# A change to a kernel

A Trainium2 kernel in raw Bass. Each change is traced through the code before it is run; then its result is given, and at the end why.

## The inputs

The reference program's inputs, by name, type and shape:

~~~text
x: float32 [16, 128, 256]
ctx_1024: float32 [16, 128, 256]
mask_Bx1xSxS2_ff0: float32 [16, 1, 128, 128]
L0_xattn_sa_ln_g: float32 [256]
L0_xattn_sa_ln_b: float32 [256]
L0_xattn_sa_in_w: float32 [768, 256]
L0_xattn_sa_in_b: float32 [768]
L0_xattn_sa_out_w: float32 [256, 256]
L0_xattn_sa_out_b: float32 [256]
L0_xattn_ca_q_ln_g: float32 [256]
L0_xattn_ca_q_ln_b: float32 [256]
L0_xattn_ca_kv_ln_g: float32 [256]
L0_xattn_ca_kv_ln_b: float32 [256]
L0_xattn_ca_in_w: float32 [768, 256]
L0_xattn_ca_in_b: float32 [768]
L0_xattn_ca_out_w: float32 [256, 256]
L0_xattn_ca_out_b: float32 [256]
L0_xattn_moe_ln_g: float32 [256]
L0_xattn_moe_ln_b: float32 [256]
L0_xattn_router_w: float32 [8, 256]
L0_xattn_router_b: float32 [8]
L0_xattn_e_fc1_w: float32 [8, 1024, 256]
L0_xattn_e_fc1_b: float32 [8, 1024]
L0_xattn_e_fc2_w: float32 [8, 256, 1024]
L0_xattn_e_fc2_b: float32 [8, 256]
L1_xattn_in_proj_w: float32 [768, 256]
L1_xattn_in_proj_b: float32 [768]
L1_xattn_out_w: float32 [256, 256]
L1_xattn_out_b: float32 [256]
L1_xattn_score_w: float32 [1, 256]
L1_xattn_score_b: float32 [1]
L2_xattn_ln1_w: float32 [256]
L2_xattn_ln2_w: float32 [256]
L2_xattn_Wq: float32 [256, 1024]
L2_xattn_Wk: float32 [256, 256]
L2_xattn_Wv: float32 [256, 256]
L2_xattn_Wo: float32 [1024, 256]
L2_xattn_Wgate: float32 [256, 1024]
L2_xattn_Wup: float32 [256, 1024]
L2_xattn_Wdown: float32 [1024, 256]
L3_xattn_Wq: float32 [256, 256]
L3_xattn_bq: float32 [256]
L3_xattn_Wk: float32 [256, 256]
L3_xattn_bk: float32 [256]
L3_xattn_Wv: float32 [256, 256]
L3_xattn_bv: float32 [256]
L3_xattn_Wo: float32 [256, 256]
L3_xattn_bo: float32 [256]
L3_xattn_ln_gamma: float32 [256]
L3_xattn_ln_beta: float32 [256]
~~~

## The kernel

This version passes the check below. Parts that the changes do not touch are left out, as marked.

~~~python
from contextlib import ExitStack
import numpy as np
import concourse.bass as bass
from concourse import mybir
F32 = mybir.dt.float32
ALU = mybir.AluOpType
ACT = mybir.ActivationFunctionType
AX = mybir.AxisListType.X
P = 128
B = 16
D = 256
C = D // P
GB = 4
G = B // GB
NT = GB * P
H = 16
DH = D // H
# ... lines 18 to 31 left out
R = 32
# ... lines 33 to 38 left out
def build(nc, A, out):
    with ExitStack() as ctx:
        def sb(name, shape, dt=F32):
            return ctx.enter_context(nc.sbuf_tensor(name, shape, dt))
        def sem(name):
            return ctx.enter_context(nc.semaphore(name))
# ... lines 45 to 60 left out
        before = shape_c[:, 8:8 + P]
        ranks = shape_c[:, 8 + P:8 + P + R]
        ebefore = shape_c[:, 8 + P + R:8 + P + R + E * E].rearrange("p (e f) -> p e f", e=E)
        steps = shape_c[:, 8 + P + R + E * E:8 + P + R + E * E + NSTEP]
        block_ids = shape_c[:, 8 + P + R + E * E + NSTEP:8 + P + R + E * E + NSTEP + NBLK]
# ... lines 66 to 69 left out
        head_rows = by_shape[:, -6:-4]
        head_scale = by_shape[:, -4:-2]
        spare_row = by_shape[:, -2:]
# ... lines 73 to 79 stand in the diff
        st = sb("st", [P, 2, GB, 6])
        mv = sb("mv", [P, 2, GB, 2])
        ve = sb("ve", [P, 2, GB])
        rstd = sb("rstd", [P, 2, GB])
        mx = sb("mx", [P, 2, H])
        psum = sb("psum", [P, 2, H])
        rden = sb("rden", [P, 2, H])
        small = sb("small", [P, 64])
        pick_gate = sb("pick_gate", [P, 2, B])
        pick_row = sb("pick_row", [P, 2, B], mybir.dt.int32)
        pick_now = sb("pick_now", [P, 2, GB], mybir.dt.int32)
# ... lines 91 to 100 left out
        def view(at, shape):
            n = int(np.prod(shape))
            assert at + n <= W, (at, n)
            v = reg[:, at:at + n]
            if len(shape) == 1:
                return v
            names = "abcdefgh"[:len(shape)]
            return v.rearrange(f"p ({' '.join(names)}) -> p {' '.join(names)}",
                               **{k: s for k, s in zip(names[:-1], shape)})
# ... lines 110 to 117 left out
        VA = view(17408, [GB, H, 2 * DH])
# ... lines 119 to 121 left out
        VP = view(8192, [2, GB, H, 2 * DH])
        PT2 = view(12288, [2, 4, 2, C, P])
        xn_a = view(16384, [GB, D])
        cn_a = view(17408, [GB, D])
        hT_a = view(18432, [C, NT])
        cT_a = view(19456, [C, NT])
        oT_a = view(20480, [2, C, 2 * P])
# ... lines 129 to 134 stand in the diff
        gatT = view(12928, [P])
        yo = view(13056, [D])
        xsT = view(20480, [C, P])
        q1T = view(20736, [C, P])
        junk = view(20992, [D])
# ... lines 140 to 163 left out
        scores4 = ctx.enter_context(nc.psum_tensor("scores4", [P, 4, 512], F32))
        banks = [scores4[:, i, :] for i in range(4)]
        banks += [ctx.enter_context(nc.psum_tensor(f"bank{i}", [P, 512], F32)) for i in range(4, 8)]
        S = banks[0:4]
        T = banks[4:6]
        Q = banks[6:8]
# ... lines 170 to 172 left out
        ld_pick = [sem(f"ld_pick{b}") for b in range(B)]
        up_in = [sem("up_in0"), sem("up_in1")]
        rows_in = [sem("rows_in0"), sem("rows_in1")]
# ... lines 176 to 182 stand in the diff
        def end_turn():
            nc.all_engine_barrier(sems_to_clear=turn_sems)
        def col(name, c):
# ... lines 186 to 192 left out
        def chained(eng, s):
            n = [0]
            def link(ins):
                n[0] += 1
# ... lines 197 to 203 stand in the diff
                    .then_inc(ld_x[g], 16)
                if g == 0:
                    sp.dma_start(w_sa[:], A["w_sa"].rearrange("(c p) n -> p c n", p=P)).then_inc(ld["sa"], 16)
# ... lines 207 to 211 left out
        def make_constants(pool):
            nc.gpsimd.memset(ident[:], 0.0).then_inc(M["const"], 1)
            nc.gpsimd.memset(ones[:], 1.0).then_inc(M["const"], 1)
            nc.gpsimd.memset(nhalf[:], -0.5).then_inc(M["const"], 1)
# ... lines 216 to 225 stand in the diff
                sp.dma_start(t[:], A["w_" + n].rearrange("(c p) n -> p c n", p=P)).then_inc(ld[n], 16)
            sp.wait_ge(M["ids_ok"], 1)
            for a in range(ID_PARTS):
# ... lines 229 to 234 left out
        def store_routed(sp, q):
            sp.wait_ge(M["rows_ok"], 2 * q + 2)
# ... lines 237 to 259 left out
        later = w_sa_flat[:, 1152:1152 + P]
        routed_T = view(l2w + 6144, [4, C, 2 * P])
# ... lines 262 to 267 stand in the diff
            FIRST, LAST = -AHEAD, N + 2
            LATE = 27
# ... lines 270 to 346 left out
            def rows_of(r):
                return slice(32 * r, 32 * r + 32)
            first_program = not cross(0)
            with nc.Block(no_gpsimd_drain=True) as block:
                @block.tensor
                def _(pe):
# ... lines 353 to 375 left out
                    def scores(b):
                        for s in range(2):
                            for c in range(C):
                                for r in range(4):
                                    ins = nc.tensor.matmul(S[r][:, (2 * s + c) * P:(2 * s + c + 1) * P],
                                                           Qs[rows_of(r), (b // GB) % 2, s, c, batch(b)],
                                                           Ks[rows_of(r), (b // GB) % 2, s, c, batch(b)],
                                                           start=True, stop=True)
                        ins.then_inc(M["s_full"], 1)
                    def scores_turned(b):
                        for s in range(2):
                            for c in range(C):
                                for r in range(4):
                                    ins = nc.tensor.matmul(S[r][:, (2 * s + c) * P:(2 * s + c + 1) * P],
                                                           Ks[rows_of(r), (b // GB) % 2, s, c, batch(b)],
                                                           Qs[rows_of(r), (b // GB) % 2, s, c, batch(b)],
# ... lines 392 to 407 stand in the diff
                        pe.wait_ge(M["o_ok"], 2 * p + 2)
                        w = stages[2 * p // B]["w"]
                        for jj in range(2):
                            for c in range(C):
                                ins = nc.tensor.matmul(bank[:, jj * D:(jj + 1) * D], oT_a[:, p % 2, c, jj * P:(jj + 1) * P],
# ... lines 413 to 423 left out
                    def value_bias(k, bank, done):
                        for n in stages[k]["loads"]:
                            pe.wait_ge(ld[n], 16)
                        pe.wait_ge(M["bv_ok"], C * (k + 1))
# ... lines 428 to 443 left out
                    if first_program:
                        pe.wait_ge(M["const"], N_CONST)
                    value_bias(0, banks[4], M["row_full"])
                    for t in range(-5, END):
                        g, phase = group_at(t)
                        if 0 <= t + 1 < N:
# ... lines 450 to 452 left out
                            if t >= 1:
                                pe.wait_ge(M["p_ok"], t)
                            scores(t + 1)
                        if g < NG:
                            if t >= 0:
                                pe.wait_ge(M["sub_ok"], t + 1)
# ... lines 459 to 473 left out
                        if 0 <= t - 1 < N:
                            pe.wait_ge(M["p_ok"], t)
                            if t - 1 == 0:
# ... lines 477 to 483 stand in the diff
                            products(t - 1)
                        if g < NG:
                            if phase == 0:
                                turn("hx1", g, x_rows, M["hx_ok"], GB * (g + 1))
# ... lines 488 to 498 left out
                        if 0 <= t < N:
                            pe.wait_ge(M["sub_ok"], t + 1)
                            if t + 1 < N:
                                pe.wait_ge(M["max_ok"], t + 2)
                            else:
                                pe.wait_ge(M["p_ok"], t)
                            scores_turned(t)
                        if 0 <= t + 1 < N:
                            pe.wait_ge(M["max_ok"], t + 2)
                            if last_in_a(t) > 0:
                                pe.wait_ge(M["a_free"], last_in_a(t))
                            for c in range(C):
                                ins = nc.tensor.transpose(banks[6][:, c * P:(c + 1) * P], mxpad[:, c * P:(c + 1) * P], ident[:])
                            ins.then_inc(M["mt_full"], 1)
# ... lines 513 to 530 left out
                def _(act):
# ... lines 532 to 544 left out
                    def by_parity(name, g, dst, scale, bias):
                        bank = await_job(act, (name, g))
                        m = int(name[1])
                        for s in range(2):
                            ins = nc.scalar.activation(dst[:, g % 2, s, m, :], bank[:, :], ACT.Identity,
                                                       scale=scale[:, s:s + 1], bias=bias[:, s, m:m + 1])
# ... lines 551 to 568 left out
                    act.wait_ge(M["bias_ok"], 2 * len(stages))
                    for t in range(-5, END):
                        g, phase = group_at(t - 1)
                        if t > -5 and g < NG:
# ... lines 573 to 578 left out
                            if phase == 3:
                                if g < 2:
                                    act.wait_ge(M["pad_ok"], g + 1)
# ... lines 582 to 587 left out
                        if g < NG:
# ... lines 589 to 594 left out
                            if phase == 2:
                                keys("k0", g)
                            if phase == 3:
# ... lines 598 to 603 stand in the diff
                                ins = nc.scalar.activation(PT2[:, t % 2, 2 * half:2 * half + 2, :, :, :].rearrange("p r s c q -> p (r s c q)"),
                                                           scores4[:, 2 * half:2 * half + 2, :].rearrange("p r n -> p (r n)"), ACT.Exp)
                            ins.then_inc(M["p_ok"], 1)
# ... lines 607 to 612 left out
                def _(pool):
                    link = chained(pool, M["pchain"])
                    n_stats = 0
                    if first_program:
                        make_constants(pool)
                        pool.wait_ge(M["const"], N_CONST)
                    for g in range(NG):
                        norms = 2 if stage_of(g)["kv"] == "norm" else 1
                        n_stats += norms * GB
                        pool.wait_ge(M["stats"], n_stats)
                        for k in range(norms):
# ... lines 624 to 629 left out
                            if g == 0:
                                pool.sem_inc(M["rstd_ok"], 1)
# ... lines 632 to 636 left out
                        if g % G == 0:
                            pool.wait_ge(M["row_ok"], g // G + 1)
                        for j in range(GB):
                            x = xres[:, (g % G) * GB + j, :]
                            pool.wait_ge(M["hx_ok"], GB * g + j + 1)
                            nc.gpsimd.tensor_tensor(x, x, out_bias[:, g // G, :], ALU.add).then_inc(M["biased"], 1)
# ... lines 643 to 657 left out
                def _(dve):
                    link = chained(dve, M["chain"])
                    def row_stats(n):
# ... lines 661 to 663 left out
                        if g > 0 and j == 0:
                            dve.wait_ge(M["hx_ok"], GB * g)
                            if norms == 2 and stage_of(g - 1)["kv"] == "norm":
                                dve.wait_ge(M["hc_ok"], GB * (g % G))
# ... lines 668 to 676 left out
                        nc.vector.bn_aggr(mv[:, 0, j, :], st[:, 0, j, :]).then_inc(M["stats"], 1)
                        if norms == 2:
                            nc.vector.bn_aggr(mv[:, 1, j, :], st[:, 1, j, :]).then_inc(M["stats"], 1)
# ... lines 680 to 687 left out
                    for t in range(FIRST, END + 1):
                        if 0 <= t + 1 < N:
                            b = t + 1
                            dve.wait_ge(M["s_full"], b + 1)
# ... lines 692 to 696 left out
                            ins.then_inc(M["max_ok"], 1)
                        if t == 2 and len(stages) > 1:
                            bank = await_job(dve, ("bias", 1))
                            nc.vector.tensor_tensor(out_bias[:, 1, :], bank[:, 0:D], row(stages[1]["ob"]), ALU.add)\
                                .then_inc(M["row_ok"], 1)
                            dve.wait_ge(M["row_ok"], 2)
                            dve.sem_inc(free(("bias", 1)), 1)
                        if pair_out(t - 1) is not None:
                            p = pair_out(t - 1)
                            bank = await_job(dve, ("y", p))
                            dve.wait_ge(M["biased"], 2 * p + 2)
                            x2 = xres[:, 2 * p % B:2 * p % B + 2, :]
                            nc.vector.tensor_tensor(x2, bank[:, :].rearrange("p (j d) -> p j d", j=2), x2, ALU.add)\
                                .then_inc(free(("y", p)), 1)
# ... lines 711 to 720 stand in the diff
                            b = t + 1
                            dve.wait_ge(M["mt_full"], b + 1)
                            for s in range(2):
                                q = Qs[:, (b // GB) % 2, s, :, batch(b)]
                                ins = nc.vector.scalar_tensor_tensor(
                                    out=q, in0=banks[6][:, 0:2 * P].rearrange("p (c q) -> p c q", c=C),
                                    scalar=spare_row[:, s:s + 1], in1=q, op0=ALU.mult, op1=ALU.add)
                            ins.then_inc(M["sub_ok"], 1)
                        if t + AHEAD < N:
                            row_stats(t + AHEAD)
                        if t == FIRST + GB - 1:
                            if first_program:
                                dve.wait_ge(ld["small"], 16 * 8)
                                dve.wait_ge(M["const"], N_CONST)
                            for k, stage in enumerate(stages):
                                for c in range(C):
                                    nc.vector.tensor_scalar(bv_cols[k][:, c * P:(c + 1) * P], ones[:, :], col(stage["bv"], c), None,
                                                            ALU.mult).then_inc(M["bv_ok"], 1)
                                q0, k0 = COLS.index(stage["bq"]) * 2, COLS.index(stage["bk"]) * 2
                                for s in range(2):
                                    nc.vector.tensor_scalar(qk_bias[:, 2 * k, s, :], cols[:, q0:q0 + C], head_rows[:, s:s + 1], None,
                                                            ALU.mult)
                                    nc.vector.tensor_scalar(qk_bias[:, 2 * k + 1, s, :], cols[:, k0:k0 + C], head_scale[:, s:s + 1],
                                                            spare_row[:, s:s + 1], ALU.mult, ALU.add).then_inc(M["bias_ok"], 1)
                            dve.wait_ge(M["rstd_ok"], 1)
                            for j in range(GB):
# ... lines 747 to 754 stand in the diff
                                nc.vector.tensor_copy(token_ids[:, :, :, :].rearrange("p b s k -> p (b s k)"),
                                                      own_ids.rearrange("p b s k -> p (b s k)")).then_inc(M["ids_ok"], 1)
                            dve.wait_ge(M["row_full"], 1)
                            nc.vector.tensor_tensor(out_bias[:, 0, :], banks[4][:, 0:D], row(stages[0]["ob"]), ALU.add)\
                                .then_inc(M["row_ok"], 1)
                        if router is not None and t == B + 2:
                            router.token_biases()
                        for q in routed("stats", t):
                            await_moved(dve, ("y", B // 2 + q))
                            router.stats(dve, link, q)
# ... lines 765 to 817 left out
        class Router:
# ... lines 819 to 831 left out
            def stats(self, dve, link, q):
# ... lines 833 to 844 left out
            def late_rstd(self, pool, link, q):
                self.deviations(pool, link, q)
                pool.sem_inc(M["late_rstd"], 1)
# ... lines 848 to 862 left out
            def affine(self, act, bank, q):
                for c in range(C):
                    ins = nc.scalar.activation(routed_T[:, q % 4, c, :], bank[:, 2 * c * P:2 * (c + 1) * P], ACT.Identity,
                                               scale=col("me_g", c), bias=col("me_b", c))
# ... lines 867 to 953 left out
                nc.vector.tensor_scalar(block_expert[:, :], block_at, E - 1.0, None, ALU.min).then_inc(M["tables"], 1)
# ... lines 955 to 959 left out
                nc.vector.tensor_scalar(block_row[:, :], finished, float(P), None, ALU.mult).then_inc(M["tables"], 1)
# ... lines 961 to 997 left out
            def keys_ahead_moved(self, act):
                act.wait_ge(M["tok_qk_ok"], 2)
                for g in range(2):
# ... lines 1001 to 1004 left out
                    for m in range(C):
                        act.wait_ge(M["kv_full"], n + 3 + m)
                        for s in range(2):
                            ins = nc.scalar.activation(tok_K[g][:, s, m, :], S[(n + 2 + m) % 4][:, :], ACT.Identity,
                                                       scale=head_scale[:, s:s + 1], bias=qk_bias[:, 1, s, m:m + 1])
# ... lines 1010 to 1024 left out
                nc.vector.tensor_tensor(gl1, logit, top.unsqueeze(2).to_broadcast([P, B, E]), ALU.subtract).then_inc(M["shifted"], 1)
# ... lines 1026 to 1030 left out
        tok_V = view(8192, [3, GB, H, 2 * DH])
# ... lines 1032 to 1037 left out
        earlier = view(12464, [E, E])
# ... lines 1039 to 1061 left out
        tok_P = w_sa_flat.rearrange("p (r s c q) -> p r s c q", r=4, s=2, c=C)
# ... lines 1063 to 1066 left out
        gat = view(20736, [GB, R])
        yo = view(20864, [D])
        tok_oT = view(21120, [C, P])
        tok_rd = view(21376, [C * P])
        tok_max = view(21632, [C * P])
        score, scoreb, n_above, n_tied, place, keep = [view(21888 + B * k, [B]) for k in range(6)]
# ... lines 1073 to 1078 stand in the diff
            if g + 1 < G:
                in_turn += [("row", g + 1), ("xg", g + 1)]
            in_turn += {1: [("hc0", 3), ("hc1", 3)], 2: [("v0", 3), ("v1", 3)]}.get(g, [])
# ... lines 1082 to 1107 left out
        def tok_rows(r):
            return slice(32 * r, 32 * r + 32)
        def mine(j):
            return slice(j * R, (j + 1) * R)
# ... lines 1112 to 1232 left out
        def l2_scale_in(dve, b):
# ... lines 1234 to 1238 left out
            nc.vector.tensor_scalar(normed_in[:, b % 2, 1, :], ctxr[:, b, :], rstd[:, 1, j:j + 1], None, ALU.mult)\
                .then_inc(M["l2_xn_ok"], 1)
        def l2_rope_queries(dve, b, h):
            name = "q" + "ab"[h]
            bank = await_done(dve, name, b)[:, :].rearrange("p (a n) -> p a n", a=A4)
            if b >= 1:
                dve.wait_ge(M["l2_roped"], 4 * b - 2)
            nc.vector.tensor_tensor(q_cos[:, h, :, :], bank, cos[0], ALU.mult)
            nc.vector.tensor_tensor(q_sin[:, h, :, :], bank, sin[0], ALU.mult).then_inc(job_moved(name, b), 1)
        def l2_rope_keys(dve, b):
            if b == 0:
                dve.wait_ge(M["tok_st_full"], 3)
            bank = await_done(dve, "kv", b)[:, 0:D].rearrange("p (h n) -> p h n", h=2)
            if b >= 1:
                dve.wait_ge(M["l2_roped"], 4 * b)
            dve.wait_ge(M["l2_values_ok"], b + 1)
# ... lines 1255 to 1257 left out
        with nc.Block(no_gpsimd_drain=True) as block:
            @block.sync
            def _(sp):
                load_down(sp, 0)
                load_down(sp, 1)
                for j in range(NBLK):
                    if j + 2 < NBLK:
                        sp.wait_ge(M["turned_in"], j + 1)
                        if j + 4 < NBLK:
                            load_ids(sp, j + 4)
                        sp.wait_ge(M["fc1_full"], FC * (j + 1))
                        load_up(sp, j + 2)
                    if j >= 1 and j + 1 < NBLK:
                        sp.wait_ge(M["fc2_full"], j)
# ... lines 1272 to 1277 left out
            def _(pool):
                for j in range(NBLK):
                    if j + 2 < NBLK:
                        gather_rows(pool, j + 2)
# ... lines 1282 to 1288 stand in the diff
                        for c in range(C):
                            nc.gpsimd.tensor_scalar(w[:, c, :], w[:, c, :], col(gain, c), None, ALU.mult).then_inc(M["tok_gains"], 1)
# ... lines 1291 to 1293 left out
            def _(pe):
                def turn_rows(j):
                    pe.wait_ge(rows_in[j % 2], 16 * (j // 2 + 1))
                    if j >= 2:
                        pe.wait_ge(M["xb_ok"], j - 1)
                    for c in range(C):
                        ins = nc.tensor.transpose(banks[6 + j % 2][:, c * P:(c + 1) * P], xb[:, j % 2, c * P:(c + 1) * P], ident[:])
                    ins.then_inc(M["turned_in"], 1)
                def up(j):
                    pe.wait_ge(up_in[j % 2], 16 * (j // 2 + 1))
                    pe.wait_ge(M["xb_ok"], j + 1)
                    for f in range(FC):
                        n = FC * j + f
                        if n >= 4:
                            pe.wait_ge(M["fc1_free"], n - 3)
# ... lines 1309 to 1311 left out
                        ins.then_inc(M["fc1_full"], 1)
                def down(j):
                    pe.wait_ge(down_in[j % 2], 16 * (j // 2 + 1))
                    pe.wait_ge(M["fc1_free"], FC * (j + 1))
                    if j >= 2:
                        pe.wait_ge(M["y_ok"], j - 1)
# ... lines 1318 to 1321 left out
                    ins.then_inc(M["fc2_full"], 1)
                pe.wait_ge(M["kv_free"], AHEAD_JOBS)
                turn_rows(0)
                for j in range(NBLK):
# ... lines 1326 to 1328 left out
                    if j == 2:
                        pe.wait_ge(M["maxed"], 4)
                        pe.wait_ge(M["xb_ok"], 4)
                        nc.tensor.matmul(sums_bank, ones[:, :], sums, start=True, stop=True).then_inc(M["scored"], 1)
# ... lines 1333 to 1337 left out
            def _(act):
                def block_rows(j):
                    act.wait_ge(M["turned_in"], j + 1)
                    for c in range(C):
                        ins = nc.scalar.activation(xbT[:, j % 2, c, :], banks[6 + j % 2][:, c * P:(c + 1) * P], ACT.Identity,
                                                   scale=col("me_g", c), bias=col("me_b", c))
# ... lines 1344 to 1374 left out
                nc.vector.tensor_scalar(gamma, sums_bank, 1.0 / (D * D), None, ALU.mult).then_inc(M["summed"], 1)
# ... lines 1376 to 1410 left out
            def _(pe):
# ... lines 1412 to 1457 left out
                def scores(g):
# ... lines 1459 to 1462 left out
                    if g > 0:
                        pe.wait_ge(M["tok_p_ok"], g)
# ... lines 1465 to 1471 left out
                    ins.then_inc(M["tok_s_full"], 1)
                def maxima_turned(g):
                    pe.wait_ge(M["tok_max_ok"], g + 1)
                    for c in range(C):
                        ins = nc.tensor.transpose(banks[6][:, c * P:(c + 1) * P], tok_max[:, c * P:(c + 1) * P], ident[:])
                    ins.then_inc(M["tok_mt_full"], 1)
                def scores_turned(g):
                    pe.wait_ge(M["tok_sub_ok"], g + 1)
                    for s in range(2):
                        for c in range(C):
                            for j in range(GB):
                                for r in range(4):
                                    a0 = (2 * s + c) * P + j * R
                                    ins = nc.tensor.matmul(S[r][:, a0:a0 + R], tok_K[g % 3][tok_rows(r), s, c, keys_of(j)],
                                                           tok_Q[tok_rows(r), g % 2, s, c, mine(j)], start=True, stop=True)
                    ins.then_inc(M["tok_st_full"], 1)
                def products(g):
                    pe.wait_ge(M["tok_p_ok"], g + 1)
                    if g >= 2:
# ... lines 1491 to 1508 stand in the diff
                    pe.wait_ge(M["tok_o_ok"], g + 1)
                    for c in range(C):
                        ins = nc.tensor.matmul(bank[:, 0:D], tok_oT[:, c, :], w_l1[:, c, 3 * D:4 * D], start=(c == 0), stop=(c == C - 1))
                    ins.then_inc(tok_done(("y", g)), 1)
                def put_back(g):
                    tok_await_moved(pe, ("y", g))
                    if g + 1 < G:
                        pe.wait_ge(M["tok_max_ok"], g + 2)
                    for j in range(GB):
                        ins = nc.tensor.matmul(S[j][:, 0:D], chosen_T[mine(j), g % 2, C * P:C * P + P], yo[mine(j), :],
                                               start=True, stop=True)
                    ins.then_inc(M["tok_put_full"], 1)
                bank = tok_claim(pe, ("bias", 0))
                pe.wait_ge(M["y_ok"], NBLK - 1)
                pe.wait_ge(M["tok_bv_ok"], C)
# ... lines 1524 to 1537 left out
                for g in range(G):
# ... lines 1539 to 1546 left out
                    if g + 1 == G:
                        pe.wait_ge(M["tok_gains"], 4 * C)
# ... lines 1549 to 1573 left out
            def _(act):
                def ctx_copy(c, g):
# ... lines 1576 to 1578 left out
                    nc.scalar.activation(tok_cT[:, c, :], bank[:, :], ACT.Copy).then_inc(tok_moved((f"hc{c}", g)), 1)
                def keys(m, g):
                    bank = tok_await(act, (f"k{m}", g))
                    if g == 3:
                        act.wait_ge(M["tok_st_full"], 1)
                    for s in range(2):
                        ins = nc.scalar.activation(tok_K[g % 3][:, s, m, :], bank[:, :], ACT.Identity,
                                                   scale=head_scale[:, s:s + 1], bias=qk_bias[:, 1, s, m:m + 1])
                    ins.then_inc(tok_moved((f"k{m}", g)), 1)
                def values(v, g):
                    bank = tok_await(act, (f"v{v}", g))
                    if g == 2:
                        act.wait_ge(M["tok_pad_ok"], 1)
                    if g == 3:
                        act.wait_ge(M["tok_nd_full"], 1)
# ... lines 1594 to 1597 left out
                def chosen_copy(g):
                    bank = tok_await(act, ("xg", g))
                    if g >= 2:
                        act.wait_ge(M["tok_put_full"], g - 1)
                    nc.scalar.activation(chosen_T[:, g % 2, :], bank[:, 0:3 * P], ACT.Copy).then_inc(tok_moved(("xg", g)), 1)
                def queries(g):
                    bank = tok_await(act, ("q", g))
                    if g >= 2:
                        act.wait_ge(M["tok_st_full"], g - 1)
                    for s in range(2):
                        for m in range(C):
                            ins = nc.scalar.activation(tok_Q[:, g % 2, s, m, :], bank[:, m * P:(m + 1) * P], ACT.Identity,
                                                       scale=head_rows[:, s:s + 1], bias=qk_bias[:, 0, s, m:m + 1])
                    ins.then_inc(tok_moved(("q", g)), 1)
                def exps(g):
                    act.wait_ge(M["tok_st_full"], g + 1)
                    if g > 0:
                        act.wait_ge(M["tok_nd_full"], g)
                    for half in range(2):
# ... lines 1617 to 1622 stand in the diff
                keys(1, 2)
                values(0, 2)
                values(1, 2)
                chosen_copy(0)
                queries(0)
                for g in range(G):
# ... lines 1629 to 1636 left out
                    if g == 1:
                        ctx_copy(0, 3)
                        ctx_copy(1, 3)
# ... lines 1640 to 1645 stand in the diff
                        keys(0, 3)
                        keys(1, 3)
            @block.vector
            def _(dve):
                link = chained(dve, M["tok_chain"])
                l2_link.append(link)
                def take(g):
                    for j in range(GB):
                        b = g * GB + j
                        dve.wait_ge(ld_pick[b], 16)
                        for k in range(2):
                            x = xres[:, b, :]
                            nc.vector.scalar_tensor_tensor(out=x, in0=picked[:, j, k, :], scalar=pick_gate[:, k, b:b + 1],
                                                           in1=x, op0=ALU.mult, op1=ALU.add).then_inc(M["taken"], 1)
                            dve.wait_ge(M["taken"], 2 * b + k + 1)
                def scored(g):
# ... lines 1662 to 1673 left out
                    ins.then_inc(M["tok_colb_ok"], 1)
                def choose(g):
# ... lines 1676 to 1692 left out
                    ins.then_inc(M["tok_gat_ok"], 1)
                    nc.vector.tensor_scalar(keep[:, own], place[:, own], TOPK - 0.5, None, ALU.is_gt)
                def maxima(g):
                    dve.wait_ge(M["tok_s_full"], g + 1)
# ... lines 1697 to 1701 left out
                    ins.then_inc(M["tok_max_ok"], 1)
                def subtract(g):
                    dve.wait_ge(M["tok_mt_full"], g + 1)
                    for s in range(2):
                        q = tok_Q[:, g % 2, s, :, :]
                        ins = nc.vector.scalar_tensor_tensor(
                            out=q, in0=banks[6][:, 0:2 * P].rearrange("p (c q) -> p c q", c=C),
                            scalar=spare_row[:, s:s + 1], in1=q, op0=ALU.mult, op1=ALU.add)
# ... lines 1710 to 1718 stand in the diff
                        dve.wait_ge(M["tok_put_full"], g)
                    nc.vector.tensor_tensor(yo, bank[:, 0:D], tok_bias, ALU.add).then_inc(tok_moved(("y", g)), 1)
                def replace(g):
                    dve.wait_ge(M["tok_put_full"], g + 1)
# ... lines 1723 to 1726 left out
                    if g + 1 == G:
                        ins.then_inc(M["tok_back"], 1)
# ... lines 1729 to 1914 left out
            def _(pool):
# ... lines 1916 to 1921 left out
                def scale(b, i):
# ... lines 1923 to 1925 left out
                    nc.gpsimd.tensor_tensor(v, v, spread(rden, n), ALU.mult).then_inc(M["l2_scaled"], 1)
# ... lines 1927 to 1980 left out
                    nc.vector.tensor_scalar(normed_mid, xres[:, b, :], rstd_mid, None, ALU.mult).then_inc(M["l2_mid_ok"], 1)
# ... lines 1982 to 1990 left out
                    nc.vector.tensor_reduce(cols_of(mx, n), v, AX, ALU.max, negate=True).then_inc(M["l2_maxed"], 1)
# ... lines 1992 to 2043 left out
def shape_tables():
# ... lines 2045 to 2051 left out
    before = p[None, :] < p[:, None]
# ... lines 2053 to 2058 left out
    head_rows = np.stack([p % 32 >= DH, p % 32 < DH], axis=1)
# ... lines 2060 to 2116 left out
~~~

## The check

Each version is built for the chip and then run in the instruction-level simulator with its race detector on. The run must end, and the outputs must be finite and agree with the reference within bounds. A version can fail by a data race, a semaphore race, a deadlock, NaN or inf, wrong values, a read of memory that it has not written, or a refusal by the build. The simulator fills memory that was never written with NaN and refuses most reads of bytes that still belong to an earlier tile.

## Change 1, to the kernel above

~~~diff
--- before.py
+++ after.py
@@ -73,7 +73,6 @@
         ident = sb("ident", [P, P])
         ones = sb("ones", [P, P])
         nhalf = sb("nhalf", [P, GB])
-        ones_half = sb("ones_half", [P, 2, 2 * DH])
         route = sb("route", [P, 2 * D])
         out_bias = route[:, :].rearrange("p (k d) -> p k d", k=2)
         qk_bias = sb("qk_bias", [P, 4, 2, C])
@@ -129,6 +128,9 @@
         rd = view(21504, [C * P])
         mxpad = view(21760, [C * P])
         bv_cols = [rd, view(19456, [C * P])]
+        den_turned = view(30208, [4 * P])
+        even_part = view(30720, [C * P])
+        den_inv = sb("den_inv", [P, 8, 2])
         xs = view(0, [GB, D])
         colb = view(12288, [GB, P])
         gat = view(12800, [GB, R])
@@ -176,7 +178,7 @@
         ids_in = [sem(f"ids_in{k}") for k in range(4)]
         y_stored = [sem("y_stored0"), sem("y_stored1")]
         down_in = [sem("down_in0"), sem("down_in1")]
-        names = ["s_full", "st_full", "mt_full", "nd_full", "a_full", "b_full", "c_full", "a_free", "b_free", "c_free", "max_ok", "sub_ok", "p_ok", "o_ok", "row_full", "row_ok", "bv_ok", "bias_ok", "pad_ok", "hx_ok", "hc_ok", "chain", "pchain", "const", "stats", "rstd_ok", "summed", "scored", "shifted", "maxed", "biased", "fc1_full", "fc1_free", "fc2_full", "y_ok", "turned_in", "xb_ok", "taken", "scattered", "exp_ok", "row_stats", "rows_ok", "chosen_ok", "rows_at", "ids_ok", "tables", "moe_chain", "kv_full", "kv_free", "tok_qk_ok", "tok_b_full", "tok_c_full", "tok_back", "tok_gains", "l2_scored", "l2_masked", "l2_maxed", "l2_probs", "l2_turned", "l2_pt_ok", "l2_values_ok", "l2_roped", "l2_scaled", "l2_divided", "l2_stats", "l2_rstd_ok", "l2_xn_ok", "l2_stats_mid", "l2_rstd_mid", "l2_mid_ok", "l2_s0_full", "l2_s1_full", "l2_s2_full", "l2_s3_full", "l2_s0_free", "l2_s1_free", "l2_s2_free", "l2_s3_free", "l2_a_full", "l2_b_full", "l2_c_full", "l2_a_free", "l2_b_free", "l2_c_free", "l2_pchain", "tok_b_free", "tok_c_free", "tok_colb_ok", "tok_gat_ok", "tok_p_ok", "tok_s_full", "tok_max_ok", "tok_mt_full", "tok_sub_ok", "tok_st_full", "tok_o_ok", "tok_nd_full", "tok_put_full", "tok_bv_ok", "tok_pad_ok", "tok_chain", "late_rstd"]
+        names = ["s_full", "st_full", "mt_full", "nd_full", "a_full", "b_full", "c_full", "a_free", "b_free", "c_free", "max_ok", "sub_ok", "p_ok", "o_ok", "row_full", "row_ok", "bv_ok", "bias_ok", "pad_ok", "hx_ok", "hc_ok", "chain", "pchain", "const", "stats", "rstd_ok", "summed", "scored", "shifted", "maxed", "biased", "fc1_full", "fc1_free", "fc2_full", "y_ok", "turned_in", "xb_ok", "taken", "scattered", "exp_ok", "row_stats", "rows_ok", "chosen_ok", "rows_at", "ids_ok", "tables", "moe_chain", "kv_full", "kv_free", "tok_qk_ok", "tok_b_full", "tok_c_full", "tok_back", "tok_gains", "l2_scored", "l2_masked", "l2_maxed", "l2_probs", "l2_turned", "l2_pt_ok", "l2_values_ok", "l2_roped", "l2_scaled", "l2_divided", "l2_stats", "l2_rstd_ok", "l2_xn_ok", "l2_stats_mid", "l2_rstd_mid", "l2_mid_ok", "l2_s0_full", "l2_s1_full", "l2_s2_full", "l2_s3_full", "l2_s0_free", "l2_s1_free", "l2_s2_free", "l2_s3_free", "l2_a_full", "l2_b_full", "l2_c_full", "l2_a_free", "l2_b_free", "l2_c_free", "l2_pchain", "tok_b_free", "tok_c_free", "tok_colb_ok", "tok_gat_ok", "tok_p_ok", "tok_s_full", "tok_max_ok", "tok_mt_full", "tok_sub_ok", "tok_st_full", "tok_o_ok", "tok_nd_full", "tok_put_full", "tok_bv_ok", "tok_pad_ok", "tok_chain", "late_rstd", "num_ok", "nd_read", "tok_num_ok", "tok_nd_read"]
         M = {n: sem(n) for n in names}
         turn_sems = range(M[names[0]].num, M[names[-1]].num + 1)
         assert len(turn_sems) == len(names)
@@ -197,7 +199,7 @@
                 ins.then_inc(s, 1)
                 eng.wait_ge(s, n[0])
             return link
-        N_CONST = 8
+        N_CONST = 4
         def first_rows(sp):
             for g in range(G):
                 sp.dma_start(xres[:, g * GB:(g + 1) * GB, :], A["x"].rearrange("b p d -> p b d")[:, g * GB:(g + 1) * GB, :])\
@@ -216,10 +218,6 @@
             pool.wait_ge(M["const"], 3)
             nc.gpsimd.affine_select(out=ident[:], in_=ident[:], compare_op=ALU.not_equal, fill=1.0, base=0,
                                     pattern=[[-1, P]], channel_multiplier=1).then_inc(M["const"], 1)
-            nc.gpsimd.memset(ones_half[:, 0, 0:DH], 0.0).then_inc(M["const"], 1)
-            nc.gpsimd.memset(ones_half[:, 0, DH:2 * DH], 1.0).then_inc(M["const"], 1)
-            nc.gpsimd.memset(ones_half[:, 1, 0:DH], 1.0).then_inc(M["const"], 1)
-            nc.gpsimd.memset(ones_half[:, 1, DH:2 * DH], 0.0).then_inc(M["const"], 1)
         def load_the_rest(sp):
             sp.dma_start(ctxr[:], A["ctx"].rearrange("b p d -> p b d")).then_inc(ld["ctx"], 16)
             for n, t in (("ca", w_ca), ("l1", w_l1), ("l3", w_l3)):
@@ -262,6 +260,12 @@
         st_r = small[:, 0:12].rearrange("p (j k) -> p j k", j=2)
         mv_r = small[:, 12:16].rearrange("p (j k) -> p j k", j=2)
         ve_r, rstd_r = small[:, 16:18], small[:, 18:20]
+        def inverse_sums(link, turned, out_):
+            link(nc.vector.transpose(turned, banks[4][:, :]))
+            sums_of = turned[:, DH:DH + 2 * (C * P - DH)].rearrange("p (u x) -> p u x", u=2)[:, :, 0:C * P - DH:32]
+            link(nc.vector.reciprocal(den_inv[:, :, :].rearrange("p n u -> p u n"), sums_of))
+            link(nc.vector.transpose(out_.rearrange("p (n u d) -> p n u d", n=8, u=2),
+                                     den_inv[:, :, :].unsqueeze(3).to_broadcast([P, 8, 2, DH])))
         def attention(stages, store=False, router=None):
             N, NG = B * len(stages), G * len(stages)
             AHEAD = 11
@@ -392,16 +396,13 @@
                                                            start=True, stop=True)
                         ins.then_inc(M["st_full"], 1)
                     def products(b):
-                        for c in range(C):
-                            for s in range(2):
+                        for odd in range(2):
+                            for c in range(C):
                                 for r in range(4):
-                                    nc.tensor.matmul(banks[4][rows_of(r), c * P:(c + 1) * P],
-                                                     VP[:, (b // GB) % 2, b % GB, 8 * c + 2 * r + 1 - s, :],
-                                                     PT2[:, b % 2, r, s, c, :], start=(s == 0), stop=(s == 1))
-                        for s in range(2):
-                            for r in range(4):
-                                ins = nc.tensor.matmul(banks[4][rows_of(r), C * P:2 * C * P], ones_half[:, s, :],
-                                                       PT2[:, b % 2, r, s, :, :], start=(s == 0), stop=(s == 1))
+                                    a0 = (2 * odd + c) * P
+                                    ins = nc.tensor.matmul(banks[4][rows_of(r), a0:a0 + P],
+                                                           VP[:, (b // GB) % 2, b % GB, 8 * c + 2 * r + odd, :],
+                                                           PT2[:, b % 2, r, 1 - odd, c, :], start=True, stop=True)
                         ins.then_inc(M["nd_full"], 1)
                     def rows_out(p):
                         bank = claim_home(pe, ("y", p))
@@ -477,7 +478,7 @@
                                 pe.wait_ge(M["row_ok"], 1)
                                 pe.wait_ge(M["pad_ok"], 1)
                             if t - 1 >= 1:
-                                pe.wait_ge(M["o_ok"], t - 1)
+                                pe.wait_ge(M["nd_read"], t - 1)
                             if (t - 1) % GB == 0:
                                 await_moved(pe, ("v0", (t - 1) // GB))
                                 await_moved(pe, ("v1", (t - 1) // GB))
@@ -598,6 +599,12 @@
                                 keys("k1", g)
                         if t < LATE:
                             routed_rows(t)
+                        if 0 <= t - 1 < N:
+                            act.wait_ge(M["nd_full"], t)
+                            if t - 1 >= 1:
+                                act.wait_ge(M["nd_read"], t - 1)
+                            nc.scalar.activation(even_part, banks[4][:, 0:2 * P], ACT.Copy, scale=head_rows[:, 1:2])\
+                                .then_inc(M["num_ok"], 1)
                         if 0 <= t < N:
                             act.wait_ge(M["st_full"], t + 1)
                             for half in range(2):
@@ -711,10 +718,14 @@
                         if 0 <= t - 1 < N:
                             b = t - 1
                             dve.wait_ge(M["nd_full"], b + 1)
-                            link(nc.vector.reciprocal(rd, banks[4][:, 2 * P:4 * P]))
-                            nc.vector.tensor_tensor(oT_a[:, (b // 2) % 2, :, (b % 2) * P:(b % 2 + 1) * P],
-                                                    banks[4][:, 0:2 * P].rearrange("p (c q) -> p c q", c=C),
-                                                    rd.rearrange("p (c q) -> p c q", c=C), ALU.mult).then_inc(M["o_ok"], 1)
+                            inverse_sums(link, den_turned, rd)
+                            dve.wait_ge(M["num_ok"], b + 1)
+                            o = oT_a[:, (b // 2) % 2, :, (b % 2) * P:(b % 2 + 1) * P]
+                            nc.vector.scalar_tensor_tensor(out=o, in0=banks[4][:, 2 * P:4 * P].rearrange("p (c q) -> p c q", c=C),
+                                                           scalar=head_rows[:, 0:1], in1=even_part.rearrange("p (c q) -> p c q", c=C),
+                                                           op0=ALU.mult, op1=ALU.add).then_inc(M["nd_read"], 1)
+                            dve.wait_ge(M["nd_read"], b + 1)
+                            nc.vector.tensor_tensor(o, o, rd.rearrange("p (c q) -> p c q", c=C), ALU.mult).then_inc(M["o_ok"], 1)
                         if t < LATE:
                             take_results(t)
                         if 0 <= t + 1 < N:
@@ -747,8 +758,8 @@
                                 nc.vector.tensor_scalar(xn_a[:, j, :], xres[:, j, :], mv[:, 0, j, 0:1], rstd[:, 0, j:j + 1],
                                                         ALU.subtract, ALU.mult).then_inc(M["hx_ok"], 1)
                             nc.vector.memset(mxpad, 0.0)
-                            nc.vector.memset(VP[:, 0, :, :, :], 0.0).then_inc(M["pad_ok"], 1)
-                            nc.vector.memset(VP[:, 1, :, :, :], 0.0).then_inc(M["pad_ok"], 1)
+                            nc.vector.memset(VP[:, 0, :, :, :], 1.0).then_inc(M["pad_ok"], 1)
+                            nc.vector.memset(VP[:, 1, :, :, :], 1.0).then_inc(M["pad_ok"], 1)
                             if first_program:
                                 nc.vector.tensor_copy(padding_ids[:, :, :], no_ids.unsqueeze(1).to_broadcast([P, ID_ROWS, 2]))\
                                     .then_inc(M["ids_ok"], 1)
@@ -1073,6 +1084,8 @@
         tok_Q = w_ca_flat[:, 0:1024].rearrange("p (k s c n) -> p k s c n", k=2, s=2, c=C)
         junk = w_ca_flat[:, 1024:2048].rearrange("p (k n) -> p k n", k=8)
         tok_bias = out_bias[:, 0, :]
+        tok_even = out_bias[:, 1, :]
+        tok_turned = junk[:, 0:4, :].rearrange("p k n -> p (k n)")
         KV = ["hc0", "hc1", "k0", "k1", "v0", "v1"]
         in_turn = [("bias", 0)] + [(n, 2) for n in KV] + [("row", 0), ("xg", 0), ("q", 0)]
         for g in range(G):
@@ -1282,7 +1295,7 @@
                     if j >= 2:
                         scatter_rows(pool, j - 2)
                     if j == 8:
-                        nc.gpsimd.memset(tok_V[:, 2, :, :, :], 0.0).then_inc(M["tok_pad_ok"], 1)
+                        nc.gpsimd.memset(tok_V[:, 2, :, :, :], 1.0).then_inc(M["tok_pad_ok"], 1)
                     if j in gains_at:
                         w, gain = gains_at[j]
                         pool.wait_ge(ld["l2"], 16 * len(grouped_at))
@@ -1491,18 +1504,15 @@
                         tok_await_moved(pe, ("v0", g))
                         tok_await_moved(pe, ("v1", g))
                     if g > 0:
-                        pe.wait_ge(M["tok_o_ok"], g)
+                        pe.wait_ge(M["tok_nd_read"], g)
                     for j in range(GB):
-                        for c in range(C):
-                            for s in range(2):
+                        for odd in range(2):
+                            for c in range(C):
                                 for r in range(4):
-                                    nc.tensor.matmul(banks[4][tok_rows(r), c * P + j * R:c * P + (j + 1) * R],
-                                                     tok_V[:, g % 3, j, 8 * c + 2 * r + 1 - s, :],
-                                                     tok_P[:, r, s, c, mine(j)], start=(s == 0), stop=(s == 1))
-                    for s in range(2):
-                        for r in range(4):
-                            ins = nc.tensor.matmul(banks[4][tok_rows(r), C * P:2 * C * P], ones_half[:, s, :],
-                                                   tok_P[:, r, s, :, :], start=(s == 0), stop=(s == 1))
+                                    a0 = (2 * odd + c) * P + j * R
+                                    ins = nc.tensor.matmul(banks[4][tok_rows(r), a0:a0 + R],
+                                                           tok_V[:, g % 3, j, 8 * c + 2 * r + odd, :],
+                                                           tok_P[:, r, 1 - odd, c, mine(j)], start=True, stop=True)
                     ins.then_inc(M["tok_nd_full"], 1)
                 def rows_out(g):
                     bank = tok_claim(pe, ("y", g))
@@ -1617,6 +1627,12 @@
                         ins = nc.scalar.activation(tok_P[:, 2 * half:2 * half + 2, :, :, :].rearrange("p r s c q -> p (r s c q)"),
                                                    scores4[:, 2 * half:2 * half + 2, :].rearrange("p r n -> p (r n)"), ACT.Exp)
                     ins.then_inc(M["tok_p_ok"], 1)
+                def even_heads(g):
+                    act.wait_ge(M["tok_nd_full"], g + 1)
+                    if g > 0:
+                        act.wait_ge(M["tok_nd_read"], g)
+                    nc.scalar.activation(tok_even, banks[4][:, 0:2 * P], ACT.Copy, scale=head_rows[:, 1:2])\
+                        .then_inc(M["tok_num_ok"], 1)
                 ctx_copy(0, 2)
                 ctx_copy(1, 2)
                 keys(0, 2)
@@ -1640,6 +1656,7 @@
                     if g == 2:
                         values(0, 3)
                         values(1, 3)
+                    even_heads(g)
                     if g + 1 < G:
                         queries(g + 1)
                     if g == 1:
@@ -1710,9 +1727,14 @@
                     ins.then_inc(M["tok_sub_ok"], 1)
                 def divide(g):
                     dve.wait_ge(M["tok_nd_full"], g + 1)
-                    link(nc.vector.reciprocal(tok_rd, banks[4][:, 2 * P:4 * P]))
-                    nc.vector.tensor_tensor(tok_oT, banks[4][:, 0:2 * P].rearrange("p (c q) -> p c q", c=C),
-                                            tok_rd.rearrange("p (c q) -> p c q", c=C), ALU.mult).then_inc(M["tok_o_ok"], 1)
+                    inverse_sums(link, tok_turned, tok_rd)
+                    dve.wait_ge(M["tok_num_ok"], g + 1)
+                    nc.vector.scalar_tensor_tensor(out=tok_oT, in0=banks[4][:, 2 * P:4 * P].rearrange("p (c q) -> p c q", c=C),
+                                                   scalar=head_rows[:, 0:1], in1=tok_even.rearrange("p (c q) -> p c q", c=C),
+                                                   op0=ALU.mult, op1=ALU.add).then_inc(M["tok_nd_read"], 1)
+                    dve.wait_ge(M["tok_nd_read"], g + 1)
+                    nc.vector.tensor_tensor(tok_oT, tok_oT, tok_rd.rearrange("p (c q) -> p c q", c=C), ALU.mult)\
+                        .then_inc(M["tok_o_ok"], 1)
                 def out_rows(g):
                     bank = tok_await(dve, ("y", g))
                     if g > 0:
~~~

### Trace

1. Hunks in order.
- `ones_half` goes.
- `den_turned` (reg 30208..30720), `even_part` (30720..30976) and `den_inv` [P, 8, 2] arrive.
- Four semaphores join the end of `names`: `num_ok`, `nd_read`, `tok_num_ok`, `tok_nd_read`.
- `N_CONST` goes from 8 to 4, and the four `ones_half` memsets leave.
- `inverse_sums` is added: DVE transpose, reciprocal, transpose.
- `products` writes four column blocks of bank 4 with no accumulation.
- The PE wait moves from `o_ok` to `nd_read`.
- ACT gains a copy of bank 4 columns 0:256, and the DVE divide is rewritten.
- The `VP` pad becomes 1.0.
- The token program gets the same: `tok_even` on `out_bias[:, 1, :]`, `tok_turned` on `junk`, pad 1.0 in slot 2, `products`, `even_heads`, `divide`.

2. Constants. Three memsets and one `affine_select` each add 1 to `const`, so 4 is reached and equals `N_CONST`. The waits in view for the full count use the name. Both removed readers of `ones_half` are in the diff; no printed line still reads it.

3. Semaphore range. `turn_sems` runs from `names[0]` to `names[-1]`, and the new names sit at the end, so they are contiguous and are cleared by `end_turn`. The total of semaphores cannot be formed from the printed lines; growth is four.

4. Do the new products pair the right probabilities and values? The old pairing was head `8 * c + 2 * r + 1 - s` with `PT2[..., r, s, c, :]`. With odd = 1 - s the new line gives head `8 * c + 2 * r + odd` and index `1 - odd`: the same pair. Offsets `(2 * odd + c) * P` are 0, 128, 256, 384, each 128 wide: the 512 fp32 of one bank. Rows are quadrant r. Every matmul has `start=True, stop=True` and its own columns. Although a start clears written-bits over the bank and quadrant, no later matmul adds to an earlier result, so the clearing costs nothing. In the token program the offset adds `j * R`, 0 to 96 in 32s, and all 512 columns are filled.

5. Where do sums land? Odd heads hold values in rows 16..31 of a quadrant, since s = 0 belongs to `p % 32 >= DH`; even heads in rows 0..15. With pads of 1.0, an even head's rows 16..31 are the sum of its probabilities, and an odd head's rows 0..15 are its sum. The `values` writes into `VP` are left out; the old sum of two heads into one quadrant requires that they touch only one half.

6. `inverse_sums` by hand. The first transpose gives `turned[32r + q%32, block*32 + v]` = product row v at query q. The slice starts at 16 and is 480 wide, split into two runs of 240. Run 0 at step 32 picks 16, 48, ..., 240: eight columns, each row 16 of an even-head block. Run 1 starts at 256: 256, 288, ..., 480, row 0 of each odd-head block. Both are sums. `den_inv[p, n, u]` receives them through the `p u n` view, 2 by 8 on each side.

The second transpose reads 32n + 16u + d as `den_inv[., n, u]` broadcast over d. Output row 32r + i, column 32n + j becomes `den_inv[32r + j, n, i // 16]`. Rows below 16 get the even inverse, the others the odd one. This matches the value rows.

7. Numerator. `even_part` is columns 0:256 times `head_rows[:, 1:2]`, one where `p % 32 < DH`. The DVE adds columns 256:512 times `head_rows[:, 0:1]`. Rows holding sums are multiplied by 0 and are finite. Then `o` is multiplied by `rd`. The values are right.

8. Operand rules. The first transpose has one fp32 PSUM input and an SBUF output; blocks are 32x32, as the Trainium skill's VectorE page describes for this engine. The `scalar_tensor_tensor` has one tensor in PSUM and one in SBUF, legal by the one-PSUM-input rule. The ACT copy takes a [P, 1] scale, which an activation accepts. The broadcast input with a zero step is the least usual operand; the shapes of input and output agree at [P, 8, 2, 16].

9. Same-engine hazards on DVE. Each call in `inverse_sums` goes through `link`, which increments and waits, so turned, `den_inv` and `rd` have landed before they are read. `o` is written with `.then_inc(M["nd_read"], 1)` and reread after `dve.wait_ge(M["nd_read"], b + 1)`. At b = 0 that is 1; at the last, N.

10. Can PE overwrite bank 4 too early? For b = 1 PE waits `nd_read` >= 1. That increment follows the linked transpose and `num_ok` >= 1, so both DVE reads and the ACT read are done. A middle b = 7 waits 7; the last waits N - 1. `rd` no longer needs guarding by PE.

Can ACT overwrite `even_part` while it is read? It waits `nd_read` >= t - 1, the previous consumer. Closed.

11. ACT and DVE on bank 4 together. After `nd_full` ACT reads columns 0:256 while the DVE transpose reads the whole bank, and no semaphore separates the two. The Trainium skill's PSUM page says two such reads of one bank and quadrant do collide on silicon. Both are reads, so no bytes conflict as data; whether the check's detector counts reads against reads is not shown. This stays open.

12. Waiting cycles. At t DVE now needs ACT's copy of t - 1. ACT first needs its moves, `routed_rows(t)` and `nd_full` >= t. PE reaches `products(t - 1)` needing p_ok t, which ACT gave one trip earlier, and `nd_read` t - 1, which DVE gave one trip earlier. ACT places the copy before the exponentials of t, and those wait `st_full` t + 1, which needs `sub_ok` t + 1 from DVE's trip t - 1 and `max_ok` from the top of trip t. No cycle. What `routed_rows` awaits is left out.

At t = N, the last, ACT still runs the copy since `0 <= t - 1 < N`, while the exponentials are skipped; END is not printed. In the token program `even_heads(g)` follows `exps(g)`, and `products(g)` needs `tok_p_ok` g + 1, `tok_nd_read` g and, for g >= 2, ACT's moves of `("v0", g)` and `("v1", g)`.

13. New storage. `mxpad` ends at 22016. `routed_T` sits at l2w + 6144 with 2048 words; l2w and W are not printed, though `view` asserts the bound. `tok_even` lies in the half of `out_bias` that only a second stage uses in view; `tok_bias` is the other half. `tok_turned` takes 512 of the 1024 words of `junk`, whose users are left out.

Token slots 0 and 1 are the same bytes as `VP` (8192..12288), so their pads are now 1.0; slot 2 is memset to 1.0 behind `tok_pad_ok`. Consistent.

14. Weighing. Algebra, pads, counts and reuse waits all close. The riskiest new access is the ACT read of bank 4 beside the DVE transpose; PE's overwrite is closed by `pe.wait_ge(M["nd_read"], t - 1)`, but the read pair is not ordered. Hidden overlap of the new views comes next. No certain fault appears, so a pass is the forecast, with a bank conflict as the chief alternative.

Verdict before the run: it passes the check (chance of passing: 66 in 100).

### Result

The version failed with a data race.

~~~text
PsumBankConflict: PSUM bank conflict (core 0): Activation READ(bank4) and the earlier DVE READ(bank4) both use PSUM bank 4, partitions 0-31, and nothing orders them: the earlier instruction is DVE instruction #57 and engine Activation is only synchronized with DVE instructions through #52.
Prior Instruction I-3455 : DVE StreamTranspose wait:S[nd_full]>=1 out=[dt.float32@reg_set+30208:[[33280, 128], [1, 512]]] in=[dt.float32@bank4_set:[[512, 128], [1, 512]]]  update:S[chain]++1
Current Instruction I-2630 : ACT Activation wait:S[nd_full]>=1 out=[dt.float32@reg_set+30720:[[33280, 128], [1, 256]]] in=[dt.float32@bank4_set:[[512, 128], [1, 256]], 0, dt.float32@shape_c_set+296:[[367, 128], [1, 1]], 0] func=ActivationFunctionType.Copy  update:S[num_ok]++1
~~~

## Trying a fix

Step 11 found it: the Activation READ(bank4) and the StreamTranspose of `inverse_sums` both wait only for `nd_full` >= 1. DVE must wait for `num_ok` before that transpose; `divide` has the same slip with `tok_num_ok`. Moving existing waits needs no further semaphore.

~~~diff
--- before.py
+++ after.py
@@ -719,6 +719,6 @@
                             b = t - 1
                             dve.wait_ge(M["nd_full"], b + 1)
+                            dve.wait_ge(M["num_ok"], b + 1)
                             inverse_sums(link, den_turned, rd)
-                            dve.wait_ge(M["num_ok"], b + 1)
                             o = oT_a[:, (b // 2) % 2, :, (b % 2) * P:(b % 2 + 1) * P]
                             nc.vector.scalar_tensor_tensor(out=o, in0=banks[4][:, 2 * P:4 * P].rearrange("p (c q) -> p c q", c=C),
@@ -1728,6 +1728,6 @@
                 def divide(g):
                     dve.wait_ge(M["tok_nd_full"], g + 1)
+                    dve.wait_ge(M["tok_num_ok"], g + 1)
                     inverse_sums(link, tok_turned, tok_rd)
-                    dve.wait_ge(M["tok_num_ok"], g + 1)
                     nc.vector.scalar_tensor_tensor(out=tok_oT, in0=banks[4][:, 2 * P:4 * P].rearrange("p (c q) -> p c q", c=C),
                                                    scalar=head_rows[:, 0:1], in1=tok_even.rearrange("p (c q) -> p c q", c=C),
~~~

Each ACT read now completes before DVE's first read of the same result, and the next ACT read already waits for `nd_read` or `tok_nd_read`. ACT awaits nothing that `inverse_sums` signals, so the earlier wait adds no cycle. The counts stay. The first conflict may have hidden an overlap of `den_turned`, `even_part`, `tok_even` or `tok_turned` with left-out storage, or a fault of the broadcast transpose; these keep the chance below certainty. Chance of passing: 80 in 100.

The patched version passed the check.

The passing run confirms that the two moved waits remove the reported conflict and leave no stall; the patched version was not run on a chip. It is a cure: each ACT read ends before DVE's first. "DVE must wait" is too strong, since ACT could wait for the transpose instead. Given up is any overlap of ACT's copy with `inverse_sums`. The token swap was not tested alone.

## Why change 1 failed

The rule comes from the Trainium skill's PSUM page: two engines may not touch one bank and quadrant at once, reads against reads included. Before the change both reads of a product were DVE's, and PE waited for `o_ok`.

On a chip, overlapping reads would go wrong: the page reports `PSUM_COLLISION`, status 1004, and mostly wrong data, ScalarE read with VectorE read included. The failing version was not run on one.

The trace in hindsight. Step 11 found the exact pair, cited the page, then left it open: "whether the check's detector counts reads against reads is not shown". The check's own list does not say so, but the page measures read against read as an error. Step 14 then wrote "No certain fault appears", which is false, and forecast a pass. The printed waits join the two reads nowhere at b = 0. What `routed_rows` awaits is left out, and the message settles that nothing orders the pair.

Step 10's "Closed" covers reuse of the bank by PE and of `even_part`, not the two readers. Step 11's remark that "no bytes conflict as data" is true but does not help: the page's rule goes by bank and quadrant, whichever bytes are read. Step 12 is right that the waits form no cycle, and the patched version, with DVE's wait placed earlier, also ran to its end.

To carry over. When a change gives a PSUM bank a second reader on another engine, look for waits that order one reader before the other, directly or through a third engine; a shared wait on the producer orders neither, and read against read in one bank and quadrant is a conflict.
